# A change to a kernel

A Trainium2 kernel in raw Bass. Each change is traced through the code before it is run; then its result is given, and at the end why.

## The inputs

From the reference program:

~~~python
kernel_name = 'mk_seq_preln_d4_jaxref_r8_e7dad8'
~~~

The reference program's inputs, by name, type and shape:

~~~text
L0_attn_x: float32 [1, 2048, 128]
L0_attn_decay_logit: float32 [128]
L0_attn_W: float32 [128, 128]
L0_attn_b: float32 [128]
L0_attn_conv_w: float32 [128, 1, 5]
L0_attn_conv_b: float32 [128]
L0_ffn_gate_w: float32 [16, 128]
L0_ffn_w1: float32 [16, 128, 64]
L0_ffn_w3: float32 [16, 128, 64]
L0_ffn_w2: float32 [16, 64, 128]
L1_attn_W_qkv: float32 [128, 384]
L1_attn_ln_gamma: float32 [8]
L1_attn_ln_beta: float32 [8]
L1_attn_W_proj: float32 [128, 128]
L1_attn_b_proj: float32 [128]
L1_ffn_gate_w: float32 [16, 128]
L1_ffn_w_gate: float32 [16, 128, 64]
L1_ffn_w_up: float32 [16, 128, 64]
L1_ffn_w_down: float32 [16, 64, 128]
L1_ffn_ws_gate: float32 [128, 64]
L1_ffn_ws_up: float32 [128, 64]
L1_ffn_ws_down: float32 [64, 128]
L2_attn_W_qkva: float32 [384, 128]
L2_attn_gamma: float32 [128]
L2_ffn_Wg: float32 [128, 8]
L2_ffn_bg: float32 [8]
L2_ffn_W1: float32 [8, 128, 256]
L2_ffn_b1: float32 [8, 256]
L2_ffn_W2: float32 [8, 256, 128]
L2_ffn_b2: float32 [8, 128]
L3_attn_proj_mat: float32 [8, 128]
L3_attn_wq: float32 [128, 128]
L3_attn_bq: float32 [128]
L3_attn_wk: float32 [128, 128]
L3_attn_bk: float32 [128]
L3_attn_wv: float32 [128, 128]
L3_attn_bv: float32 [128]
L3_attn_wo: float32 [128, 128]
L3_attn_bo: float32 [128]
L3_attn_ln1_g: float32 [128]
L3_attn_ln1_b: float32 [128]
L3_attn_w1: float32 [128, 512]
L3_attn_b1: float32 [512]
L3_attn_w2: float32 [512, 128]
L3_attn_b2: float32 [128]
L3_attn_ln2_g: float32 [128]
L3_attn_ln2_b: float32 [128]
L3_ffn_W1: float32 [128, 512]
L3_ffn_b1: float32 [512]
L3_ffn_W2: float32 [512, 128]
L3_ffn_b2: float32 [128]
~~~

## The kernel

This version passes the check below. Parts that the changes do not touch are left out, as marked.

~~~python
from contextlib import ExitStack
import numpy as np
import concourse.bass as bass
from concourse import mybir
F32 = mybir.dt.float32
F32R = mybir.dt.float32r
U32 = mybir.dt.uint32
ALU = mybir.AluOpType
ACT = mybir.ActivationFunctionType
AX = mybir.AxisListType
P = 128
T = 2048
CH = 512
NC = T // CH
TL = CH // P
NH, HD = 16, 8
# ... lines 17 to 79 left out
PIECES = pieces()
READY_AT = {name: i + 1 for i, p in enumerate(PIECES) for name in p[2]}
class Ffn:
    def __init__(self, key, norm, tail, experts, blocks, up, gate, down, func, topk=0, spread=0,
                 spread_every=1, plain_block=None):
        self.key, self.norm, self.tail, self.experts, self.blocks = key, norm, tail, experts, blocks
# ... lines 86 to 94 left out
for _f in FFNS:
    _f.block0, _f.spread0, _f.router0 = _blk, _sp, _rt
    _blk += NC * _f.blocks
    _sp += NC * _f.spread
    _rt += NC * (1 if _f.experts else 0)
    _f.dense = not _f.experts
    _f.lag = 2 if _f.dense else 3
ROUTED = {f.norm: f for f in FFNS if f.experts}
LAST_NORM = 8
def build(nc, x_in, w_split, w_exact, w_raw, out):
    with ExitStack() as ctx:
# ... lines 106 to 173 left out
        def raw(name, a=0, n=None):
            o, w = RAW_AT[name]
            return WR[:, o + a:o + a + (w - a if n is None else n)]
# ... lines 177 to 217 left out
        hl_ready = sem("hl_ready")
# ... lines 219 to 229 left out
        masked = [sem("masked_dve"), sem("masked_pool")]
# ... lines 231 to 267 left out
        class Chain:
            def __init__(self, eng, s):
                self.eng, self.s, self.n = eng, s, 0
            def __call__(self, ins):
                self.n += 1
                ins.then_inc(self.s, 1)
                self.eng.wait_ge(self.s, self.n)
# ... lines 275 to 547 left out
        def yt_free(eng, t, c):
            if count(t, c):
                eng.wait_ge(yt_turned, count(t, c))
        def block_no(f, c, b):
            return f.block0 + f.blocks * c + b
# ... lines 553 to 555 left out
        def body_start(eng, t, c):
            if count(t, c):
                eng.wait_ge(yt_ready, count(t, c))
        def count_y(t, c):
            return {0: 0, 2: NC, 6: 2 * NC}[t] + c
        def ffn_steps(f):
            return [(c * f.blocks + b, c, b) for c in range(NC) for b in range(f.blocks)]
        def lagged(f, c, b, lag):
            k = c * f.blocks + b
            last = k == NC * f.blocks - 1
            return [divmod(i, f.blocks) for i in range(k - lag, k + (1 if last else -lag + 1)) if i >= 0]
        def in_stage(f, c, b, depth):
            return c * f.blocks + b >= depth
# ... lines 569 to 578 left out
        def hooks(f, c, b, hook, tail_late):
            if f is FFN0 and (c, b) == (0, 0):
                hook(12)
            for pos in STEPS_AT[f.blocks].get(b, ()):
                hook(pos)
            if b == (min(f.lag + tail_late, f.blocks - 1) if c else tail_late):
# ... lines 585 to 587 left out
        def ffn_pe(pe, f, c, hook):
# ... lines 589 to 598 left out
            def up(c, b):
                n = block_no(f, c, b)
# ... lines 601 to 608 left out
            def spread(c, b):
                if f.dense or b == f.plain_block or b % f.spread_every:
                    return
                n = block_no(f, c, b)
# ... lines 613 to 617 left out
                nc.tensor.matmul(SP[:, :], WE[0:2 * NH, o:o + P], SCT[0:2 * NH, bass.ds(c % 2 * CH, CH)],
                                 start=True, stop=True).then_inc(spread_full, 1)
            def down(c, b):
                n = block_no(f, c, b)
                if b == 0:
                    y_bank_free(pe, f.tail, c)
                    if f.experts == 8:
                        s = SCT[0:2 * NH, bass.ds(c % 2 * CH, CH)]
                        bh, bl = wh("b2_2")
                        nc.tensor.matmul(Y[:, :], bh[0:2 * NH, :], s, start=True, stop=False)
                        nc.tensor.matmul(Y[:, :], bl[0:2 * NH, :], s, start=False, stop=False)
                pe.wait_ge(hl_ready, n + 1)
                mm3(Y[:, :], wh(f.down, b * P), (rbuf[n % 2][:, :], rbuf[2 + n % 2][:, :]),
                    b == 0 and f.experts != 8, b == f.blocks - 1).then_inc(down_done, 1)
            for b in range(f.blocks):
                up(c, b)
                for at_ in lagged(f, c, b, 1 if f.gate else 0):
                    spread(*at_)
                for at_ in lagged(f, c, b, f.lag):
                    down(*at_)
                hooks(f, c, b, hook, 0)
        def ffn_act(a, chain, f, c, hook):
            if c == 0:
                body_start(a, f.tail, 0)
            def act(c, b):
                n = block_no(f, c, b)
                a.wait_ge(first_full, n + 1)
                if in_stage(f, c, b, 2):
                    a.wait_ge(hl_ready if f.dense else mul_done if f.gate else h_ready, n - 1)
                if f.gate:
                    nc.scalar.activation(AO[n % 2], G[n % 2][:, :], ACT.Silu).then_inc(act_done, 1)
                else:
                    bias = {"ffn2": "b1_2", "ffn3": "b1_3", "ffn4": "fb1"}[f.key]
                    nc.scalar.activation(AO[n % 2], G[n % 2][:, :], ACT.Relu, bias=raw(bias, b, 1))\
                        .then_inc(act_done, 1)
            def high(c, b):
                n = block_no(f, c, b)
                a.wait_ge(h_ready, n + 1)
                if in_stage(f, c, b, 2):
                    a.wait_ge(down_done, n - 1)
                nc.scalar.activation(rbuf[n % 2][:, :], HO[n % 3], ACT.Copy).then_inc(hh_ready, 1)
            def result(c):
                yt_free(a, f.tail, c)
                a.wait_ge(down_done, block_no(f, c, f.blocks - 1) + 1)
                bias = {"ffn3": raw("b2_3"), "ffn4": raw("fb2")}.get(f.key, zero)
                nc.scalar.activation(YT[:, :], Y[:, :], ACT.Identity, bias=bias).then_inc(yt_ready, 1)
            for b in range(f.blocks):
                act(c, b)
                if not f.dense:
                    for at_ in lagged(f, c, b, 2 if f.gate else 1):
                        high(*at_)
                if c and b == f.lag - 1:
                    result(c - 1)
                hooks(f, c, b, hook, 0)
            if c == NC - 1:
                result(c)
        def ffn_dve(v, chain, f, c, hook):
            if c == 0:
                body_start(v, f.tail, 0)
            def gate(c, b):
                n = block_no(f, c, b)
                v.wait_ge(act_done, n + 1)
                v.wait_ge(second_full, n + 1)
                if in_stage(f, c, b, 2):
                    v.wait_ge(h_ready, n - 1)
                nc.vector.tensor_tensor(MO[n % 2], AO[n % 2], U[n % 2][:, :], ALU.mult).then_inc(mul_done, 1)
            def weigh(c, b):
                n = block_no(f, c, b)
                v.wait_ge(mul_done if f.gate else act_done, n + 1)
                if in_stage(f, c, b, 3):
                    v.wait_ge(hl_ready, n - 2)
                src = MO[n % 2] if f.gate else AO[n % 2]
                if b == f.plain_block:
                    nc.vector.tensor_copy(HO[n % 3], src).then_inc(h_ready, 1)
                else:
                    v.wait_ge(spread_full, f.spread0 + f.spread * c + b // f.spread_every + 1)
                    nc.vector.tensor_tensor(HO[n % 3], src, SP[:, :], ALU.mult).then_inc(h_ready, 1)
            def split(c, b):
                n = block_no(f, c, b)
                v.wait_ge(act_done, n + 1)
# ... lines 698 to 704 stand in the diff
                    for at_ in lagged(f, c, b, 1):
                        weigh(*at_)
                elif f.dense:
# ... lines 708 to 722 stand in the diff
                    work()
        def stage0_pe(pe, c, hook):
            if c == 0:
                pe.wait_ge(made_ready, 1)
                pe.wait_ge(x32_ready, NC)
            pe.wait_ge(xl_ready, min(c + 2, NC))
            bank_, e = (Y, SP)[c % 2][:, :], c % 2
            if c >= 2:
                pe.wait_ge(yt_ready, c - 1)
            for k in range(TAPS):
                mm3(bank_, wh("taps", k * P), (chunk(XH, c, k), chunk(XL, c, k)), k == 0, False)
            pe.wait_ge(s_low, c + 1)
            mm3(bank_, wh("wt0s"), (rbuf[e][:, :], rbuf[2 + e][:, :]), False, True).then_inc(y_full, 1)
        def stage0_act(a, chain, c, hook):
            yt_free(a, 0, c)
            a.wait_ge(y_full, c + 1)
            nc.scalar.activation(YT[:, :], (Y, SP)[c % 2][:, :], ACT.Identity, bias=bias0).then_inc(yt_ready, 1)
        def stage0_dve(v, chain, c, hook):
            e = c % 2
            if hook and c < 2:
                return
            if c >= 2:
                v.wait_ge(y_full, c - 1)
            nc.vector.tensor_copy(rbuf[e][:, :], chunk(S0, c)).then_inc(s_high, 1)
            v.wait_ge(s_high, c + 1)
            nc.vector.tensor_tensor(rbuf[2 + e][:, :], chunk(S0, c), rbuf[e][:, :].bitcast(F32), ALU.subtract)\
                .then_inc(s_low, 1)
        UN = 2 * TL
        NU = NC * UN
        HU = NH // 2
        GR = 2 * NH
        QN = [S0[:, 0:CH], S0[:, CH:2 * CH]]
        KN = [S0[:, 2 * CH:3 * CH], S0[:, 3 * CH:4 * CH]]
        Zf = Z[:, :, :].rearrange("p a b -> p (a b)")
        AT = [Zf[:, 0:CH], Zf[:, CH:2 * CH]]
        qc, kc = Zf[:, 2 * CH:3 * CH], Zf[:, 3 * CH:4 * CH]
        KM = [B[:, 4 * k_:4 * k_ + 4, :].rearrange("p a b -> p (a b)").rearrange("p (h t) -> p h t", h=NH)
              for k_ in range(2)]
        PRB = [buf[8], buf[9]]
        PT = [buf[10], buf[11]]
        WK = sb("WK", [P, 3, CH])
        sqq, sqk = WK[:, 0, :], WK[:, 1, :]
        sdev, rstd = WK[0:GR, 2, :], WK[0:GR, 0, :]
        A32w = WK[:, 2, :]
        VTD = KVT[:, :, :, :].rearrange("p s j m -> p (s j m)").rearrange("p (w s t) -> p w s t", s=2, t=WIN)
        def VQ(c):
            return Y if c else R
        def attn_early_pe(pe, b):
# ... lines 771 to 789 stand in the diff
            if step == 0:
                pe.wait_ge(xl_ready, count(2, c) + 1)
                if c:
                    pe.wait_ge(v_placed, 2 * c)
                else:
                    pe.wait_ge(weights_sb, FFN0.router0 + NC)
                mm3(R[:, :], wh("wqk1c", 0), xs, True, True).then_inc(qkv_full, 1)
            if step == 1:
                pe.wait_ge(centred, 2 * c + 1)
                mm3(R[:, :], wh("wqk1c", P), xs, True, True).then_inc(qkv_full, 1)
            if step == 2:
                pe.wait_ge(centred, 2 * c + 2)
                nc.tensor.matmul(R[0:GR, :], raw("mean_k"), sqk, start=True, stop=False)
                nc.tensor.matmul(R[0:GR, :], raw("mean_q"), sqq, start=False, stop=True).then_inc(var_full, 1)
            if step == 3:
                if c:
                    y_bank_free(pe, 2, c - 1)
                else:
                    pe.wait_ge(var_read, 1)
                mm3(VQ(c)[:, :], wh("wv1"), xs, True, True).then_inc(qkv_full, 1)
            if step == 4:
                if not c:
                    pe.wait_ge(v_copied, 1)
                pe.wait_ge(rstd_qk, c + 1)
                nc.tensor.matmul(R[:, :], raw("spread_k")[0:GR, :], rstd, start=True, stop=True).then_inc(rstd_full, 1)
            if step == (4 if c else 5):
                if c:
                    pe.wait_ge(v_copied, c + 1)
                else:
                    pe.wait_ge(qk_read, 1)
                nc.tensor.matmul(VQ(c)[:, :], raw("spread_q")[0:GR, :], rstd, start=True, stop=True).then_inc(rstd_full, 1)
        def attn_values_pe(pe, c, half):
            pe.wait_ge(v_copied, c + 1)
            if half == 0:
                pe.wait_ge(qk_read, 2 * c + 2)
            else:
                pe.wait_ge(v_placed, 2 * c + 1)
            for w in range(4):
                i = nc.tensor.transpose(R[:, w * P:(w + 1) * P],
                                        VTD[:, 4 * half + w, :, :].rearrange("p s t -> p (s t)"), ident)
            i.then_inc(v_turned, 1)
        def attn_prepare_act(a, c, step):
            if step in (0, 1):
                src, sq, dst = ((R, sqq, qc), (R, sqk, kc))[step]
                a.wait_ge(qkv_full, 3 * c + 1 + step)
                if c and step == 0:
                    a.wait_ge(qk_ready, 2 * c)
                nc.scalar.activation(sq, src[:, :], ACT.Square)
                nc.scalar.activation(dst, src[:, :], ACT.Copy).then_inc(centred, 1)
            if step == 2:
                a.wait_ge(var_full, c + 1)
                if c >= 2:
                    a.wait_ge(al_ready, c - 1)
                nc.scalar.activation(sdev, R[0:GR, :], ACT.Sqrt, bias=epsv[0:GR, :]).then_inc(var_read, 1)
            if step == 3:
                a.wait_ge(qkv_full, 3 * c + 3)
                if c:
                    a.wait_ge(v_turned, 2 * c)
                for s_ in range(2):
                    i = nc.scalar.activation(VTD[:, :, s_, :], VQ(c)[:, :].rearrange("p (w t) -> p w t", t=WIN), ACT.Copy)
                i.then_inc(v_copied, 1)
        def attn_values_act(a, c, half):
            a.wait_ge(v_turned, 2 * c + half + 1)
            if c:
                a.wait_ge(o_full, UN * (c - 1) + 4 * half + 4)
            src = R[:, :].rearrange("p (i w q h d) -> p i w q h d", i=2, w=2, q=HU, h=2)
            for s_ in range(2):
                rows = slice(64 * s_, 64 * s_ + 64)
                for i_ in range(2):
                    for w in range(2):
                        i = nc.scalar.activation(VB[rows, 2 * half + i_, :, w, s_, 0:HD],
                                                 src[rows, i_, w, :, s_, :], ACT.Copy)
            i.then_inc(v_placed, 1)
        def attn_prepare_dve(v, c, step):
            if step == 2:
                v.wait_ge(var_read, c + 1)
                nc.vector.reciprocal(rstd, sdev).then_inc(rstd_qk, 1)
            if step == 4:
                for k, (bank_, x, dst) in enumerate(((R, kc, KN), (VQ(c), qc, QN))):
                    v.wait_ge(rstd_full, 2 * c + k + 1)
# ... lines 870 to 876 left out
        def attn_mask(e_, eng, tile, u, done):
            c, i_ = tile // TL, tile % TL
            if tile >= NC * TL:
                return
            eng.wait_ge(qk_ready, 2 * c + 1)
            if tile >= 2:
                eng.wait_ge(s_full, 2 * (tile - 2) + 1 + u)
            for h in range(HU * u, HU * u + HU):
                i = e_.tensor_scalar(KM[tile % 2][:, h, :], KN[c % 2][:, i_ * P:(i_ + 1) * P],
                                     raw("head_mask", h, 1), None, ALU.mult)
            i.then_inc(done, 1)
        def attn_pe(pe, c, hook):
            def scores(N):
# ... lines 890 to 893 left out
                pe.wait_ge(masked[u], tile + 1)
# ... lines 895 to 929 left out
            for n in range(UN):
                N = c * UN + n
                if n == 6 and nxt:
                    attn_prepare_pe(pe, c + 1, 4)
# ... lines 934 to 937 left out
                if n == 0:
                    attn_values_pe(pe, c, 1)
# ... lines 940 to 946 left out
                if n in (2, 3, 4, 5) and nxt:
                    attn_prepare_pe(pe, c + 1, n - 2)
                if n == 7 and nxt:
                    attn_values_pe(pe, c + 1, 0)
# ... lines 951 to 959 left out
        def attn_turn_pe(pe, c):
            pe.wait_ge(o_read, (c + 1) * TL)
            if c + 1 < NC:
                pe.wait_ge(qk_read, 2 * c + 4)
            for j in range(TL):
                i = nc.tensor.transpose(Y[:, j * P:(j + 1) * P], AT[c % 2][:, j * P:(j + 1) * P], ident)
            i.then_inc(a_turned, 1)
        def attn_project_pe(pe, c):
            pe.wait_ge(piece_ready, READY_AT["wproj"])
            pe.wait_ge(al_ready, c + 1)
            mm3(Y[:, :], wh("wproj"), (rbuf[0][:, :], rbuf[1][:, :]), True, True).then_inc(y_full, 1)
        def attn_out_act(a, c):
            a.wait_ge(a_turned, c + 1)
            if c:
                a.wait_ge(al_ready, c)
            nc.scalar.activation(A32w, Y[:, :], ACT.Copy).then_inc(a32_ready, 1)
        def attn_project_act(a, c):
            yt_free(a, 2, c)
            a.wait_ge(y_full, count_y(2, c) + 1)
            nc.scalar.activation(YT[:, :], Y[:, :], ACT.Identity, bias=raw("bproj")).then_inc(yt_ready, 1)
        def attn_project_dve(v, c):
            v.wait_ge(a32_ready, c + 1)
            if c:
                v.wait_ge(y_full, count_y(2, c))
            nc.vector.tensor_copy(rbuf[0][:, :], A32w).then_inc(ah_ready, 1)
            v.wait_ge(ah_ready, c + 1)
            nc.vector.tensor_tensor(rbuf[1][:, :], A32w, rbuf[0][:, :].bitcast(F32), ALU.subtract)\
                .then_inc(al_ready, 1)
        def attn_act(a, chain, c, hook):
            nxt = c + 1 < NC
            def probs(N):
                a.wait_ge(s_read, N + 1)
                nc.scalar.activation(PRB[N % 2], PRB[N % 2], ACT.Exp).then_inc(p_ready, 1)
            def evac(N):
                a.wait_ge(p_turned, N + 1)
                if N >= 2:
                    a.wait_ge(o_full, N - 1)
                nc.scalar.activation(PT[N % 2], U[N % 2][:, :], ACT.Copy).then_inc(pt_ready, 1)
            if c == 0:
                body_start(a, 2, 0)
            for n in range(UN):
                N = c * UN + n
                probs(N)
                if N:
                    evac(N - 1)
                if n == 1:
                    attn_values_act(a, c, 1)
                if n == 2 and c:
                    attn_out_act(a, c - 1)
                if n == 4 and c:
                    attn_project_act(a, c - 1)
                attn_hooks(n, c, hook, 4)
                if n in (2, 3, 4, 5) and nxt:
                    attn_prepare_act(a, c + 1, n - 2)
            if nxt:
                attn_values_act(a, c + 1, 0)
            else:
                evac(NU - 1)
                attn_out_act(a, c)
                attn_project_act(a, c)
        def attn_dve(v, chain, c, hook):
            nxt = c + 1 < NC
            def finish(tile):
                v.wait_ge(o_full, 2 * tile + 2)
                c_, i_ = tile // TL, tile % TL
                O = SP[:, 0:HU * 36].rearrange("p (q w h d) -> p q w h d", q=HU, w=2, h=2)
                for w in range(2):
                    rows = slice(64 * w, 64 * w + 64)
                    i = nc.vector.reciprocal(orec[rows, :].rearrange("p (q h) -> p q h", h=2),
                                             O[rows, :, w, :, HD])
                chain(i)
                for w in range(2):
                    rows = slice(64 * w, 64 * w + 64)
                    for h2 in range(2):
                        i = nc.vector.tensor_tensor(
                            AT[c_ % 2][rows, i_ * P:(i_ + 1) * P].rearrange("p (q h d) -> p q h d", h=2, d=HD)[:, :, h2, :],
                            O[rows, :, w, h2, 0:HD],
                            bcast(orec[rows, :].rearrange("p (q h) -> p q h", h=2)[:, :, h2].unsqueeze(2),
                                  [64, HU, HD]), ALU.mult)
                i.then_inc(o_read, 1)
# ... lines 1040 to 1045 stand in the diff
                v.wait_ge(s_full, N + 1)
                Sv = G[u][:, :].rearrange("p (h k) -> p h k", k=WIN)
                chain(nc.vector.tensor_reduce(amax[:, HU * u:HU * u + HU], Sv, AX.X, ALU.max))
                if N >= 2:
                    v.wait_ge(p_turned, N - 1)
                nc.vector.tensor_tensor(PRB[u].rearrange("p (h k) -> p h k", k=WIN), Sv,
                                        bcast(amax[:, HU * u:HU * u + HU].unsqueeze(2), [P, HU, WIN]), ALU.subtract)\
                    .then_inc(s_read, 1)
                if n == 6 and nxt:
                    attn_prepare_dve(v, c + 1, 4)
                if u == 0:
                    attn_mask(nc.vector, v, N // 2 + 1, 0, masked[0])
                elif N > 1:
                    finish(N // 2 - 1)
                if n == 0 and c == 0:
                    hook(-1)
                if n == 3 and c:
                    attn_project_dve(v, c - 1)
                attn_hooks(n, c, hook, 5)
                if n == 5 and nxt:
                    attn_prepare_dve(v, c + 1, 2)
            if not nxt:
                finish(NU // 2 - 1)
# ... lines 1069 to 1075 stand in the diff
                attn_hooks(n, c, hook, 4)
                work()
        SB = [(U[0], G[1], G[0]), (U[1], SP, Y)]
        def scan_start(eng, c):
            if c == 0:
                body_start(eng, 4, 0)
            elif c >= 2:
                eng.wait_ge(yt_ready, count(4, c - 1))
        def scan_pe(pe, c, hook):
            scan_start(pe, c)
            xs = (chunk(XH, c, PAD), chunk(XL, c, PAD))
            pe.wait_ge(piece_ready, READY_AT["wqkva"])
            pe.wait_ge(xl_ready, count(4, c) + 1)
            for k in range(3):
                mm3(SB[c % 2][k][:, :], wh("wqkva", (2 - k) * P), xs, True, True).then_inc(scan_in, 1)
        def scan_act(a, chain, c, hook):
            scan_start(a, c)
            a.wait_ge(scan_in, 3 * c + 1)
            nc.scalar.activation(buf[c % 2], SB[c % 2][0][:, :], ACT.Sigmoid).then_inc(sig_ready, 1)
        def scan_dve(v, chain, c, hook):
            scan_start(v, c)
            v.wait_ge(sig_ready, c + 1)
            v.wait_ge(scan_in, 3 * c + 2)
            chain(nc.vector.tensor_tensor_scan(buf[2], buf[c % 2], SB[c % 2][1][:, :], 0.0 if c == 0 else carry,
                                               ALU.mult, ALU.add))
            chain(nc.vector.tensor_copy(carry, buf[2][:, CH - 1:CH]))
            v.wait_ge(scan_in, 3 * c + 3)
            yt_free(v, 4, c)
            nc.vector.tensor_tensor(YT[:, :], buf[2], SB[c % 2][2][:, :], ALU.mult).then_inc(yt_ready, 1)
        UL = 16
        UALL = 2 * NC * UL
        TB = [G[0], G[1], U[0]]
        AHEAD = len(TB)
        def PB(cp):
            return U[1] if cp else R
        TURNED = [U[1], TN]
        KVB = [SP, R]
        OB = [SP, R]
        MB = [buf[0], buf[1]]
        RB = [buf[2], buf[3]]
        AB = [buf[4], buf[5]]
        SN = [buf[6], buf[7]]
        CS = [buf[8], buf[9]]
        P32 = [buf[10], buf[11]]
        FH, FL = wh("w1_2", 0, 4 * CH)
        V4 = STG[:, 0:2, :]
        A32 = VT3 = STG[:, 2, :]
        KS = [[t_[:, k:k + CH] for t_ in wh("keys_parts", 0, 2 * CH) for k in (0, CH)],
              [FH[:, k * CH:(k + 1) * CH] for k in range(4)]]
        TURN = 2.0 * float(np.pi)
        VSTEP = 4
        def proj_no(cp, s_):
            return min(cp, NC) * 5 + max(0, cp - NC) * 4 + s_
        def lin_proj_pe(pe, cp, s_):
            c = cp % NC
            xs = (chunk(XH, c, PAD), chunk(XL, c, PAD))
            k = proj_no(cp, s_)
            if s_ == 0:
                pe.wait_ge(xl_ready, count(6, c) + 1)
            if k:
                pe.wait_ge(proj_sb, k)
            else:
                pe.wait_ge(weights_sb, FFN2.router0 + NC)
            if cp and s_ == 0:
                pe.wait_ge(v4_ready, min(cp, NC))
            if s_ == VSTEP:
                mm3(PB(cp)[:, :], wh("wv3"), xs, True, True).then_inc(proj_full, 1)
            else:
                mm3(PB(cp)[:, :], wh("wk3" if cp < NC else "wq3", s_ * P), xs, True, True).then_inc(proj_full, 1)
        def lin_turn_pe(pe, cp):
            k = proj_no(cp, VSTEP)
            pe.wait_ge(proj_sb, k + 1)
            for j in range(TL):
                i = nc.tensor.transpose(PB(cp)[:, j * P:(j + 1) * P], VT3[:, j * P:(j + 1) * P], ident)
            i.then_inc(vt_turned, 1)
        def lin_turn_act(a, cp):
            k = proj_no(cp, VSTEP)
            a.wait_ge(vt_turned, cp + 1)
            if cp >= 2:
                a.wait_ge(unit_used, UL * (cp - 1))
# ... lines 1156 to 1168 left out
        def lin_split(e_, g, cp, s_):
# ... lines 1170 to 1180 left out
            e_.tensor_tensor(dst[lo, :], P32[s_ % 2][lo, :], dst[lo, :].bitcast(F32), ALU.subtract)\
# ... lines 1182 to 1358 left out
        def lin_dve(v, chain, cp, hook):
# ... lines 1360 to 1362 left out
            for n in range(UL):
# ... lines 1364 to 1367 left out
                if cp == NC and n == 1:
                    v.wait_ge(kv_turned, 1)
                    v.wait_ge(kvt_cleared, 1)
                    for s_ in range(2):
                        for j in range(4):
                            at_ = lambda ap2: ap2.rearrange("p (g k d) -> p g k d", g=4, d=HD)[:, :, j, :]
                            i = nc.vector.tensor_copy(at_(KVT[:, s_, j, :]), at_(TURNED[s_][:, j * P:(j + 1) * P]))
# ... lines 1375 to 1408 left out
        def slots():
# ... lines 1410 to 1412 left out
            for k, (body, t, n, c) in enumerate(bodies):
                tail = tails.pop() if tails else None
                if t is not None:
# ... lines 1416 to 1425 left out
        def walk(which, eng, chain, do_front, do_tail):
            late = False
            for body, c, tail, norm, route in slots():
                was_late, late = late, body == "stage0" or isinstance(body, Ffn) and body.dense
                late_norm = norm if not late else route if was_late else None
                def hook(pos):
# ... lines 1432 to 1434 left out
                    elif pos >= EARLY:
                        if body in (FFN0, FFN2):
                            early = (attn_early_pe, attn_early_act, attn_early_dve) if body is FFN0 else \
                                (lin_early_pe, lin_early_act, lin_early_dve)
                            early[which](eng, pos - EARLY)
# ... lines 1440 to 1447 left out
                if isinstance(body, Ffn):
                    (ffn_pe, ffn_act, ffn_dve)[which](*([eng] + ([chain] if which else []) + [body, c, hook]))
                else:
# ... lines 1451 to 1454 left out
                    BODY[body][which](*([eng] + ([chain] if which == 2 or which == 1 and body not in ("keys", "queries") else []) + args))
# ... lines 1456 to 1482 left out
        def _(g):
            chain = Chain(g, pool_chain)
            state = [0]
            def work(limit):
# ... lines 1487 to 1490 left out
                _, kind, _, at_, _, n = PIECES[i]
# ... lines 1492 to 1497 left out
                if kind == "exact":
                    nc.gpsimd.tensor_scalar(WE[:, at_:at_ + n], s_, 1.0, 0.0, ALU.mult, ALU.add)\
                        .then_inc(piece_ready, 1)
                else:
                    hi = WH[:, at_:at_ + n]
                    chain(nc.gpsimd.tensor_scalar(hi, s_, 1.0, 0.0, ALU.mult, ALU.add))
                    nc.gpsimd.tensor_tensor(WL[:, at_:at_ + n], s_, hi.bitcast(F32), ALU.subtract)\
# ... lines 1505 to 1538 left out
        def _(v):
# ... lines 1540 to 1562 left out
            def split_made(at_, n):
                o = SPLIT_AT["wt0s"][0] + at_
                chain(nc.vector.tensor_copy(WH[:, o:o + n], made[:, at_:at_ + n]))
                nc.vector.tensor_tensor(WL[:, o:o + n], made[:, at_:at_ + n], WH[:, o:o + n].bitcast(F32),
# ... lines 1567 to 1602 left out
def kernel(**inputs):
# ... lines 1604 to 1613 left out
    def blocks(a):
# ... lines 1615 to 1621 left out
    w = {
        "gate0": wide(f["L0_ffn_gate_w"].T), "w1_0": experts(f["L0_ffn_w1"]), "w3_0": experts(f["L0_ffn_w3"]),
        "w2_0": blocks(f["L0_ffn_w2"].reshape(-1, P)),
# ... lines 1625 to 1628 left out
        "wd1": blocks(np.concatenate([f["L1_ffn_w_down"].reshape(-1, P), f["L1_ffn_ws_down"], z64.T], axis=0)),
        "wqkva": f["L2_attn_W_qkva"].T, "gate2": wide(f["L2_ffn_Wg"]), "w1_2": experts(f["L2_ffn_W1"]),
        "w2_2": blocks(f["L2_ffn_W2"].reshape(-1, P)),
        "b2_2": rows(np.tile(np.stack([f["L2_ffn_b2"], np.zeros_like(f["L2_ffn_b2"])], axis=1).reshape(NH, P), (2, 1))),
        "wq3": four_times(f["L3_attn_wq"]), "wk3": four_times(f["L3_attn_wk"]), "wv3": f["L3_attn_wv"], "wo3": f["L3_attn_wo"],
        "w1_3": f["L3_attn_w1"], "w2_3": blocks(f["L3_attn_w2"]), "fw1": f["L3_ffn_W1"], "fw2": blocks(f["L3_ffn_W2"]),
# ... lines 1635 to 1648 left out
    for at_, name in ((0, "q"), (NH, "k")):
        w["mean_" + name] = (k[:, None] // HD + at_ == k[None, :2 * NH]).astype(np.float32) / HD
        w["spread_" + name] = rows((k[:2 * NH, None] == k[None, :] // HD + at_).astype(np.float32))
# ... lines 1652 to 1674 left out
~~~

## The check

Each version is built for the chip and then run in the instruction-level simulator with its race detector on. The run must end, and the outputs must be finite and agree with the reference within bounds. A version can fail by a data race, a semaphore race, a deadlock, NaN or inf, wrong values, a read of memory that it has not written, or a refusal by the build. The simulator fills memory that was never written with NaN and refuses most reads of bytes that still belong to an earlier tile. The race detector takes semaphore waits and drains, with what follows from them, as order. Queue order serves between TensorE's matmuls and transposes, except in the row-tile case below; on another engine it does not order a compute instruction's write after an earlier compute instruction's read, whatever the distance. It also counts as data races, when nothing orders them, two engines on one PSUM bank and 32-partition quadrant, reads included; two matmuls from different row tiles of one tiling mode into one bank and quadrant; and two Pool instructions in which different Q7 cores both read or both write the same 16 partitions, the cores being counted from each operand's start partition. A wait on an engine's compute instruction covers its earlier compute instructions. Most reads of SBUF or PSUM bytes last written under another tensor's name are refused, padding included.

## Change 1, to the kernel above

~~~diff
--- before.py
+++ after.py
@@ -698,7 +698,8 @@
                 if in_stage(f, c, b, 2):
                     v.wait_ge(down_done, n - 1)
                 nc.vector.tensor_copy(rbuf[n % 2][:, :], AO[n % 2]).then_inc(hh_ready, 1)
-                low(nc.vector, v, f, n)
+                if not low_on_pool(f, c, b):
+                    low(nc.vector, v, f, n)
             for b in range(f.blocks):
                 if f.gate:
                     gate(c, b)
@@ -708,15 +709,22 @@
                     split(c, b)
                 else:
                     weigh(c, b)
+                if not f.dense and (c, b) == (NC - 1, f.blocks - 1):
+                    for k in (2, 1):
+                        low(nc.vector, v, f, block_no(f, c, f.blocks - k))
                 hooks(f, c, b, hook, 1)
         def low(e_, eng, f, n):
             eng.wait_ge(hh_ready, n + 1)
+            if e_ is nc.vector and n:
+                eng.wait_ge(hl_ready, n)
             e_.tensor_tensor(rbuf[2 + n % 2][:, :], AO[n % 2] if f.dense else HO[n % 3],
                              rbuf[n % 2][:, :].bitcast(F32), ALU.subtract).then_inc(hl_ready, 1)
+        def low_on_pool(f, c, b):
+            return c * f.blocks + b < NC * f.blocks - 2
         def ffn_pool(g, chain, f, c, hook, work):
             for b in range(f.blocks):
-                if not f.dense:
-                    for at_ in lagged(f, c, b, 2):
+                for at_ in lagged(f, c, b, 0 if f.dense else 2):
+                    if low_on_pool(f, *at_):
                         low(nc.gpsimd, g, f, block_no(f, *at_))
                 hooks(f, c, b, hook, 0)
                 if b % 3 == 2:
@@ -771,19 +779,20 @@
             if b == 0:
                 pe.wait_ge(made_ready, 2)
                 pe.wait_ge(piece_ready, READY_AT["wv1"])
-            if b < 6:
-                attn_prepare_pe(pe, 0, b)
-            if b == 6:
-                attn_values_pe(pe, 0, 0)
+            if b != 4:
+                if b < 7:
+                    attn_prepare_pe(pe, 0, b if b < 4 else b - 1)
+                else:
+                    attn_values_pe(pe, 0, 0)
         def attn_early_act(a, b):
             if b < 4:
                 attn_prepare_act(a, 0, b)
-            if b == 6:
+            if b == 7:
                 attn_values_act(a, 0, 0)
         def attn_early_dve(v, b):
             if b == 3:
                 attn_prepare_dve(v, 0, 2)
-            if b == 5:
+            if b == 6:
                 attn_prepare_dve(v, 0, 4)
         def attn_prepare_pe(pe, c, step):
             xs = (chunk(XH, c, PAD), chunk(XL, c, PAD))
@@ -1040,6 +1049,7 @@
             if c == 0:
                 body_start(v, 2, 0)
                 attn_mask(nc.vector, v, 0, 0, masked[0])
+                attn_mask(nc.vector, v, 0, 1, masked[1])
             for n in range(UN):
                 N = c * UN + n
                 u = n % 2
@@ -1069,7 +1079,7 @@
                 attn_project_dve(v, c)
         def attn_pool(g, chain, c, hook, work):
             if c == 0:
-                attn_mask(nc.gpsimd, g, 0, 1, masked[1])
+                g.wait_ge(masked[1], 1)
             for n in range(UN):
                 if n % 2 == 0:
                     attn_mask(nc.gpsimd, g, c * TL + n // 2 + 1, 1, masked[1])
~~~

### Trace

1. The hunks, in order.
 - `split`: DVE calls `low` only when `low_on_pool` is false (dense FFNs; AO, rbuf, `hl_ready`).
 - `ffn_dve`: on a routed FFN's last block, DVE does the last two `low`s.
 - `low`: a DVE call also waits `hl_ready >= n`.
 - `low_on_pool`, `ffn_pool`: Pool takes every block but the last two, with lag 0 if dense and 2 if routed.
 - Early attention: PE steps 4, 5 and values move from b = 4, 5, 6 to 5, 6, 7; ACT values move to 7, DVE step 4 to 6 (bank R).
 - `attn_dve`, `attn_pool`: the tile 0, u = 1 mask goes to DVE, and Pool waits `masked[1] >= 1` (KM[0], heads 8 to 15).

2. Block coverage. `lagged(f, c, b, 0)` is `range(k, k + 1)` on ordinary trips, and `range(k, k + 1)` on the last. So dense Pool visits each k once and skips the last two, which `split` does on DVE. For lag 2, k = 0 and 1 give nothing, k = 2 gives block 0, and the last trip gives k-2, k-1, k. Pool keeps only k-2 = total-3. DVE then does `for k in (2, 1)`, which is total-2 and total-1. Each block is done once, so `hl_ready` reaches the old totals.

3. `hl_ready` now has two incrementers within one FFN. Can a wait be met by different increments? Inside one FFN all Pool increments come first. DVE's total-2 waits `hl_ready >= n`, that is, all earlier lows. Its total-1 waits for total-2's increment. Across FFNs, Pool's next low waits `hh_ready, n + 1`. That increment comes from DVE `split` or ACT `high` after `body_start`, which waits for the previous body's `yt_ready`. `result` waited for `down_done` of the last block, and `down` waited for `hl_ready, n + 1`. The two sources stay in one order.

4. Dense hazards on Pool. It reads AO[n % 2] and rbuf[n % 2], and writes rbuf[2 + n % 2].
 - AO written: `split` waits `act_done, n + 1` before its copy, and Pool waits for the copy's `hh_ready`.
 - AO overwritten by act n+2: that waits `hl_ready >= n + 1`, which is low n.
 - rbuf[2 + n % 2] still read by PE's down n-2: `split` waits `down_done, n - 1` before raising `hh_ready`, so Pool's write follows.
 - rbuf[n % 2] overwritten by split n+2: that waits for down n, which waits for low n.
 All four close through printed waits.

5. Is the Pool operand legal? The Trainium skill's PSUM page says GpSimd cannot touch PSUM. AO is the destination of an ACT copy-out from G and is indexed as rows of an SBUF buffer are, like HO, which Pool already reads. AO's definition is left out, but the PSUM names seen (G, U, SP, Y, R, TN) already account for eight banks. Both inputs and the output start on the same partitions, so each Q7 core handles its own partitions.

6. Dense deadlock: Pool is now paced by the FFN. Suppose Pool's tail hook at (c, 2) waits for DVE's tail, which is one block later at (c, 3). Pool has already done low(c, 2), since `low` precedes `hooks`. act(c, 3) needs low(c, 1); split(c, 3) needs down(c, 1), which PE does at trip 3 with lag 2 and which needs low(c, 1). Even act(c + 1, 0) needs only low(c, 2). So DVE reaches its hook at (c, 3), and (c + 1, 0) too. In the last chunk, the DVE low of total-2 needs Pool's total-3, one trip earlier, so slack shrinks but remains one block.

7. Could Pool's `work` now be too late for a weight that a dense FFN waits for? The dense keys visible, "ffn3" and "ffn4", use `fw1`, `w1_3` and kin of layer 3. The linear attention before them takes `STG` for V4 and VT3. If STG is the piece staging, pieces are finished by then; its definition and `work`'s limit are left out. The printed lines show no piece left for the dense bodies.

8. Routed end, with 8 blocks as the example. DVE trip 7 does gate(7), weigh(6), weigh(7), low(6), low(7). low(6) needs `hh_ready` of 6 and Pool's low(5).
 - Pool's low(5) comes at its trip 7, before that trip's hooks, with hh(5) raised earlier.
 - high(6) needs down(4), done in PE trip 7 (lag 3, last trip does 4 to 7) after low(4) at Pool trip 6.
 - high(7) needs down(5), hence low(5).
 - PE down(6) and down(7) need DVE's two lows, issued before DVE's hooks; ACT's highs also precede its hooks.
 No cycle. HO[n % 3] is not rewritten before these reads inside the FFN, and the next body starts after `yt_ready`.

9. Early PE and DVE at trip 6. PE step 5 waits `qk_read, 1`, which DVE step 4 gives at its hook 6. Does DVE get there while PE stands in hook 6? gate(6) needs up(6), weigh(5) needs spread(5) (lag 1), and PE does both before hook 6. Its HO wait needs low(2), from Pool trip 4. Then DVE waits `rstd_full, 1`, from PE hook 5, which waits `rstd_qk` from DVE hook 3. DVE's `qk_read, 1` frees R, PE writes VQ(0) = R, and DVE reads it. This closes.

10. Trip 7. PE waits `v_copied, 1` and `qk_read, 2`, then transposes into R. ACT's hook 7 waits `v_turned, 1`, after ACT's highs and before `result(NC - 1)`. PE's hook 7 comes after its downs, none of which needs that result. R's earlier readers are covered by `qk_read, 2`. Do b = 7 and only b = 7 arrive? The new PE branch is an `else`, so b = 8 would repeat the transposes, and a missing 7 would starve `attn_values_act`'s consumers. The emission of `EARLY` positions and FFN0's block count are left out. An eight-block FFN0 with one position per block fits both versions, and nothing printed contradicts it.

11. Masks. DVE writes KM[0] heads 0 to 7, then 8 to 15, after `body_start(v, 2, 0)` and `qk_ready >= 1`. The operands match the u = 0 call. `masked[1]` gets DVE's increment first; Pool waits for it before adding its own for tile 1. PE's wait of tile + 1 = 1 can therefore be met only by DVE's increment. Pool's tile 2 rewrite of KM[0] waits `s_full >= 2`, the u = 1 scores of tile 0. Tile numbers on Pool start at `n // 2 + 1` = 1, so nothing is written twice. Pool's tile 1 write now also follows DVE's `body_start`, which covers FFN0's old readers of that memory.

12. Names. `low` and `low_on_pool` are defined in `build` before any body is walked, so the closures resolve. No memory is added.

13. Weighing. The riskiest new access is Pool's dense write of rbuf[2 + n % 2]; `v.wait_ge(down_done, n - 1)` ahead of the copy that raises `hh_ready` closes it. The shared `hl_ready` is closed by `eng.wait_ge(hl_ready, n)`. The remaining doubt is a hang through unprinted hook positions (step 10) or Pool hooks (step 6). The forecast is a pass.

Verdict before the run: it passes the check (chance of passing: 77 in 100).

### Result

The version passed the check.

## Why change 1 passed

A near version failed with a semaphore race:

~~~text
SemaphoreRace: DVE (I-4084) increments semaphore 146:hl_ready from 30 to 31 and is not ordered after PE (I-7971)'s wait for it >= 30, which can be met by Pool (I-300) (incremented it to 30) and also by this update: on hardware the wait may pass after either.
~~~

From that version to this one:

~~~diff
--- before.py
+++ after.py
@@ -716,4 +716,6 @@
         def low(e_, eng, f, n):
             eng.wait_ge(hh_ready, n + 1)
+            if e_ is nc.vector and n:
+                eng.wait_ge(hl_ready, n)
             e_.tensor_tensor(rbuf[2 + n % 2][:, :], AO[n % 2] if f.dense else HO[n % 3],
                              rbuf[n % 2][:, :].bitcast(F32), ALU.subtract).then_inc(hl_ready, 1)
~~~

The change lets two engines raise `hl_ready` within one FFN (before it, DVE did so in dense FFNs and Pool in routed ones): Pool for every block of an FFN but its last two, DVE for those two. PE's `pe.wait_ge(hl_ready, n + 1)` needs every increment that it does not count to be ordered after the wait or after the increments that it counts.

Pool's low of the third-last block and DVE's low of the second-last are on different queues. Each has its own `eng.wait_ge(hh_ready, n + 1)`, which orders neither after the other. The added lines do: `if e_ is nc.vector and n:` with `eng.wait_ge(hl_ready, n)` make DVE wait for all n earlier lows.

The near version lacks exactly those two lines. Its message names the handover: DVE's update from 30 to 31 is not ordered after PE's wait for 30, which Pool's increment was to meet. With n = 30 for the DVE low, the missing wait is `hl_ready >= 30`. Once it stands, DVE's increment can only follow a count of 30, so it cannot be one of the first 30.

The way back, DVE to Pool, needs no line: the next FFN's `hh_ready` comes from engines that pass `body_start`, after `result` waited for the last `down_done`, hence the last `hl_ready`. The rule for such a `wait_ge` on increments of 1 is that an increment which the wait does not count is ordered after that wait or after the increments that the wait counts.

On a chip. No chip run of this version is shown, and a pass in the simulator leaves that open.

The trace in hindsight. Step 3 decided it: it names DVE's wait for all earlier lows and the return path through `body_start`, and the near version's message shows the first is needed. Step 5 rested on left-out lines (AO's definition), as did step 7 (`STG`, the `work` limit), step 6 (Pool's hook positions) and step 10 (`EARLY` positions, FFN0's block count). The pass settles, for the simulator, the hang doubts of steps 6 and 10, the late-weight doubt of step 7, and the build's acceptance of the Pool operand in step 5.

To carry over. When the increments of one counting semaphore are divided between two engines, check at each handover that the second engine's increment is ordered after the first engine's last one, or after every wait that does not count it, and check the way back as well.
